# A change to a kernel

A Trainium2 kernel in raw Bass. Each change is traced through the code before it is run; then its result is given, and at the end why.

## The inputs

The reference program's inputs, by name, type and shape:

~~~text
x: float32 [32, 128, 256]
ctx_1024: float32 [32, 128, 256]
mask_BxS2_ik0: int32 [32, 128]
g_xattn: float32 [2]
g_ffn: float32 [2]
L0_xattn_W_Q: float32 [256, 256]
L0_xattn_b_Q: float32 [256]
L0_xattn_W_K: float32 [256, 256]
L0_xattn_b_K: float32 [256]
L0_xattn_W_V: float32 [256, 256]
L0_xattn_b_V: float32 [256]
L0_xattn_W_O: float32 [256, 256]
L0_xattn_b_O: float32 [256]
L0_ffn_router_w: float32 [256, 8]
L0_ffn_router_b: float32 [8]
L0_ffn_W1: float32 [8, 256, 1024]
L0_ffn_b1: float32 [8, 1024]
L0_ffn_W2: float32 [8, 1024, 256]
L0_ffn_b2: float32 [8, 256]
L1_xattn_Wq: float32 [256, 256]
L1_xattn_Wk: float32 [256, 256]
L1_xattn_Wv: float32 [256, 256]
L1_ffn_router_w: float32 [8, 256]
L1_ffn_w_gate: float32 [8, 512, 256]
L1_ffn_w_up: float32 [8, 512, 256]
L1_ffn_w_down: float32 [8, 256, 512]
~~~

## The kernel

This version passes the check below. Parts that the changes do not touch are left out, as marked.

~~~python
from contextlib import ExitStack
import numpy as np
import concourse.bass as bass
from concourse import mybir
F32 = mybir.dt.float32
F32R = mybir.dt.float32r
I32 = mybir.dt.int32
U32 = mybir.dt.uint32
ACT = mybir.ActivationFunctionType
ALU = mybir.AluOpType
AX = mybir.AxisListType
B, S, D, NH, DK = 32, 128, 256, 16, 16
T = B * S
E = 8
F0, F1 = 1024, 512
G = 4
NG = B // G
TS = 256
REG = T + TS
NT = (2 * T - E) // TS + E
ROW = D + 1
W0N = 2 * F0 + 8 * D + 8
W1N = 2 * 2 * F1 + 4 * D
EPS = 1e-5
JIT = 0.02
MAGIC = 0x5F3759DF
NEG_L, NEG_R = 320000.0, 3125.0
NPB, NPT = 3, 3
SHIFT = ((0, 0, 0, 0), (0, 0, 0, 0))
C_ID, C_UT, C_ONE, C_CAUS = 0, 128, 256, 384
C_IOTA = 512
C_REG = C_IOTA + 32
C_LT = C_REG + 32
C_TILE = C_LT + 64
C_TOK = C_TILE + NT - E
C_PAD = C_TOK + 2 * B
NC_ = C_PAD + ROW
def constants():
# ... lines 39 to 44 left out
    c[:, C_IOTA:C_IOTA + 32] = np.tile(np.arange(E), G)
    c[:, C_REG:C_REG + 32] = np.tile(np.arange(E) * REG, G)
# ... lines 47 to 53 left out
class Mark:
    def __init__(self, sem, keys, step=1):
        self.sem, self.step, self.n = sem, step, 0
        self.keys = [k if isinstance(k, tuple) else (k,) for k in keys]
        self.value = {k: (i + 1) * step for i, k in enumerate(self.keys)}
    def __getitem__(self, key):
        return self.sem, self.value[key if isinstance(key, tuple) else (key,)]
    def __call__(self, *key):
        assert self.keys[self.n] == key, (self.sem.name, key, self.keys[self.n])
        self.n += 1
        return self.sem, self.step
class Chain:
    def __init__(self, sem):
        self.sem, self.n = sem, 0
    def up(self):
        self.n += 1
        return self.sem, 1
    @property
    def now(self):
        return self.sem, self.n
class Once:
    def __init__(self, eng):
        self.eng, self.been = eng, {}
    def wait_ge(self, sem, n):
        if n > self.been.get(sem.name, 0):
            self.eng.wait_ge(sem, n)
            self.been[sem.name] = n
class Part:
    def __init__(self, g, lo, hi):
        self.g, self.lo, self.hi, self.n, self.key = g, lo, hi, hi - lo, (g, lo)
        self.js, self.bs = slice(lo, hi), slice(g * G + lo, g * G + hi)
        self.e0 = 16 * g + 4 * hi + 8
        late = g == NG - 1
        self.lt = (self.e0 + 4, self.e0 + 5)
        self.e1 = self.e0 + 6
        (self.max, self.index, self.sel, self.gates, self.exp, self.gates2, self.rk, self.rank, self.rows, self.scatter) = (
            self.e1 + k for k in ((1, 1, 1, 1, 1, 2, 2, 3, 3, 3) if late else (1, 2, 2, 3, 3, 4, 3, 4, 5, 6)))
PARTS = [Part(g, 0, G) for g in range(NG - 1)] + [Part(NG - 1, 0, G - 1), Part(NG - 1, G - 1, G)]
NU = 4 * B
FIRST, LAST = -21, 147
X0, Q0, K0, V0 = (6, 7), (8, 9), (0, 2), (10, 11)
def grp(s, k):
    g, m = divmod(s - k + 16, 16)
    return g if m == 0 and 0 <= g < NG else None
def bat(s, k):
    b, m = divmod(s - k, 4)
    return b if m == 0 and 0 <= b < B else None
def program(nc, A):
    ctx = ExitStack()
    with ctx:
        def sb(name, shape, dt=F32):
            return ctx.enter_context(nc.sbuf_tensor(name, shape, dt))
        def mark(name, keys, step=1):
            return Mark(ctx.enter_context(nc.semaphore(name)), keys, step)
        def chain(name):
            return Chain(ctx.enter_context(nc.semaphore(name)))
        xs_d = [nc.dram_tensor(n, (E * REG, ROW), F32, kind="Internal").ap() for n in ("xs_scr", "xs1_scr")]
        ys_d = [nc.dram_tensor(n, (2 * T, D), F32, kind="Internal").ap() for n in ("ys_scr", "ys1_scr")]
        cst = sb("cst", [128, NC_])
        X = sb("X", [128, B, D])
        KXR = sb("KXR", [128, 2 * 4096], F32R)
        PTR = sb("PTR", [128, 4096], F32R)
        VA = sb("VA", [128, 3, 2, NH, 17])
        WR = sb("WR", [128, 4, 2, 2, D], F32R)
        QR = sb("QR", [128, 2, 2, 2, 512], F32R)
# ... lines 119 to 121 left out
        XR = sb("XR", [128, 2, G, ROW])
        OT = sb("OT", [128, 2, 2, 2, 128], F32R)
        U4 = sb("U4", [128, 4 * ROW + 4 * D + 4])
        MK = sb("MK", [128, 2, G, 128], F32R)
        IR = sb("IR", [128, 128], F32R)
        rw = sb("rw", [128, 2, 2, E])
        rb = sb("rb", [128, E])
        bqk = sb("bqk", [128, 3, 2])
# ... lines 130 to 140 left out
        LG = sb("LG", [128, G, E])
# ... lines 142 to 144 left out
        MM = sb("MM", [128, 2, G, E])
        SEL = sb("SEL", [128, G, E])
        rt = sb("rt", [128, 8, G, E])
        RK = sb("RK", [128, 2, G, E])
        PX = sb("PX", [128, G, E])
        PM = sb("PM", [128, 2, G, E])
        PF = sb("PF", [128, 2, G])
        PI = sb("PI", [128, 2, 2, G], I32)
        GA = sb("GA", [128, 2, 2, B])
        GT = sb("GT", [128, 2, 2, B])
        CR = sb("CR", [128, B + 1, E])
# ... lines 156 to 162 left out
        KX = KXR[:, :].rearrange("p (r z m h k) -> p r z m h k", r=2, z=2, m=2, h=8)
        KXF = KXR[:, :].bitcast(F32).rearrange("p (r n) -> p r n", r=2)
        XS = QR[:, 0, :, 0, :]
        WH = KXR[:, 0:4096]
        WL = KXR[:, 4096:8192]
        HS = [v.rearrange("p (z f n) -> p z f n", z=2, f=8) for v in (PTR[:, 0:4096], WR[:, :, :, :, :].rearrange("p w z t n -> p (w z t n)"))]
        XT = PTR[:, 0:2048].rearrange("p (z t n) -> p z t n", z=2, t=2)
        CT = PTR[:, 2048:4096].rearrange("p (z t n) -> p z t n", z=2, t=2)
        XRf = XR[:, :, :, :].rearrange("p k g d -> p (k g d)")
        b2s = XRf[:, 6 * D:8 * D].rearrange("p (r d) -> p r d", r=2)
        WS = XRf[:, 0:8 * D].rearrange("p (w t n) -> p w t n", w=4, t=2)
        KT = U1[:, 0:4096].bitcast(F32R).rearrange("p (r b z m k) -> p r b z m k", r=2, b=G, z=2, m=2)
        LT = U2[:, 0:1024].rearrange("p (t n) -> p t n", t=2)
        XN = U2[:, 1024:2048].rearrange("p (g d) -> p g d", g=G)
        XR2 = U2[:, 2048:2048 + 2 * G * ROW].rearrange("p (k g d) -> p k g d", k=2, g=G)
        CX = U2[:, 2048:4096].rearrange("p (r t n) -> p r t n", r=2, t=2)
        PB = U3[:, 0:1536].rearrange("p (r h k) -> p r h k", r=3, h=4)
        PT = U3[:, 1536:3072].rearrange("p (r h k) -> p r h k", r=3, h=4)
        MI = U3[:, 3072:3584].bitcast(I32).rearrange("p (g k) -> p g k", g=G)
        MF = U3[:, 3584:4096].rearrange("p (g k) -> p g k", g=G)
        HB = U3[:, 0:4096].rearrange("p (r f n) -> p r f n", r=2, f=8)
        YF = [u[:, i * 2048:(i + 1) * 2048].rearrange("p (k g d) -> p k g d", k=2, g=G) for u in (U1, U2, U3) for i in range(2)]
        YL = U4[:, 0:8 * D].rearrange("p (r k d) -> p r k d", r=4, k=2)
        ON = U4[:, 4 * D:6 * D].rearrange("p (r d) -> p r d", r=2)
        xt = U4[:, 0:4 * ROW].rearrange("p (r a d) -> p r a d", r=2, a=2)
        yo = U4[:, 4 * ROW:4 * ROW + 4 * D].rearrange("p (r a d) -> p r a d", r=2, a=2)
        PS = [ctx.enter_context(nc.psum_tensor(f"ps{i}", [128, 512], F32)) for i in range(8)]
        SB_, PTB, OB, BK, BO_, HBK, YB, XB = PS[0:3], PS[3:5], PS[5], PS[6], PS[7], PS[0:4], PS[4:6], PS[6:8]
        ident = cst[:, C_ID:C_ID + 128]
        oview = A["out"].rearrange("b s d -> s b d")
        xin = A["x"].rearrange("b s d -> s b d")
        def xr(g):
            return XR if g < NG - 1 else XR2
        LL = range(2)
# ... lines 197 to 228 left out
        m_s, m_t, m_av = (mark(n, units) for n in ("m_s", "m_t", "m_av"))
        m_xt, m_q, m_k, m_v = (mark(n, gt2) for n in ("m_xt", "m_q", "m_k", "m_v"))
        m_ot, m_op = mark("m_ot", range(B)), mark("m_op", range(B))
        m_lt, m_lg, m_rk = mark("m_lt", prt2), mark("m_lg", prts), mark("m_rk", prts)
        v_mx, a_p, a_pt = (mark(n, units) for n in ("v_mx", "a_p", "a_pt"))
        a_xt, v_xt, a_q, v_q, a_k, v_k, a_v = (mark(n, gt2) for n in ("a_xt", "v_xt", "a_q", "v_q", "a_k", "v_k", "a_v"))
# ... lines 235 to 242 left out
        v_rs2, a_xr, p_tok, v_lg, v_sel, v_ga1, a_gx, v_ga, v_rk, v_pi = (
            mark(n, prts) for n in ("v_rs2", "a_xr", "p_tok", "v_lg", "v_sel", "v_ga1", "a_gx", "v_ga", "v_rk", "v_pi"))
        v_xr = mark("v_xr", prts)
        a_lt = mark("a_lt", prt2)
# ... lines 247 to 257 left out
        v_c, p_c = chain("v_c"), chain("p_c")
        def w_cols(L, wb, n):
            nf, o2 = NFs[L], (2 * F0, 4 * F1)[L]
            if n < 2:
                fw = (F0, F1)[L] // 2
                return wb[:, 0:o2].rearrange("p (q f) -> p q f", q=o2 // (2 * fw))[:, :, n * fw:(n + 1) * fw]
            half = nf * D // 2
            return wb[:, o2 + (n - 2) * half:o2 + (n - 1) * half]
        def w_raw(L, n):
            if n < 2:
                return U1[:, n * 1024:(n + 1) * 1024].rearrange("p (q f) -> p q f", q=(2, 4)[L])
            return U1[:, n * 1024:n * 1024 + NFs[L] * D // 2]
        def uses_bk(L):
            out = []
            for s in range(FIRST, LAST):
                for name, at, empty in (("xt", X0, v_xt), ("q", Q0, v_q), ("k", K0, v_k), ("v", V0, a_v)):
                    for n in range(2):
                        if (g := grp(s, at[n])) is not None:
                            out.append(((name, g, n), empty[L, g, n]))
                for p in PARTS:
                    for t in range(2):
                        if s == p.lt[t]:
                            out.append((("lt", p.key, t), a_lt[(L,) + p.key + (t,)]))
                    if s == p.e1:
                        out.append((("lg", p.key), v_lg[(L,) + p.key]))
                    if s == p.rk:
                        out.append((("rk", p.key), v_rk[(L,) + p.key]))
            return out
        before = {}
        for L in LL:
            uses = uses_bk(L)
            for (_, empty), (use, _) in zip(uses, uses[1:]):
                before[(L,) + use] = empty
        def bank_free(w, *use):
            if use in before:
                w.wait_ge(*before[use])
        def banks_out(w, L):
            w.wait_ge(*a_p[L, NU - 1])
            w.wait_ge(*a_pt[L, NU - 1])
            w.wait_ge(*v_on[L, B - 1])
            w.wait_ge(*a_v[L, NG - 1, 1])
            w.wait_ge(*v_rk[(L,) + PARTS[-1].key])
            if L == 0:
                w.wait_ge(*v_xup[0, B - 1])
        def experts_out(w, L):
            w.wait_ge(*m_dn[L, NT - 1, 1])
            w.wait_ge(*m_y[L][L, NT - 1, 1])
            w.wait_ge(*v_h[L, NT - 1, 3])
            w.wait_ge(*p_w3[L, NT - 1])
            w.wait_ge(*d_fy[(NT - 1) % 2][L, NT - 1, 1])
            w.wait_ge(*d_fy[NT % 2][L, NT - 2, 1])
        def three(e, o, left, right, first, done):
            (wh, wl), (xh, xl) = left, right
            e.matmul(o, wh, xh, start=first, stop=False)
            e.matmul(o, wh, xl, start=False, stop=False)
            return e.matmul(o, wl, xh, start=False, stop=done)
        def pe_proj(e, L, wi, src, m):
            ms = slice(m * 128, m * 128 + 128)
            for t in range(2):
                ins = three(e, BK[:, :], (WR[:, wi, 0, t, ms], WR[:, wi, 1, t, ms]), (src[:, 0, t], src[:, 1, t]), t == 0, t == 1)
            return ins
        def pe_attention(e, w, L):
            if L == 1:
                experts_out(w, 0)
            for s in range(FIRST, LAST):
# ... lines 323 to 346 left out
                for t in range(2):
                    if (g := grp(s, X0[t])) is not None:
                        w.wait_ge(*v_ln1[L, g])
                        bank_free(w, L, "xt", g, t)
                        for j in range(G):
                            ins = e.transpose(BK[:, j * 128:(j + 1) * 128], XN[:, j, t * 128:(t + 1) * 128], ident)
                        ins.then_inc(*m_xt(L, g, t))
                for m in range(2):
                    if (g := grp(s, Q0[m])) is not None:
                        w.wait_ge(*s_wl[L, 0])
                        w.wait_ge(*v_xt[L, g, 1])
                        bank_free(w, L, "q", g, m)
                        pe_proj(e, L, 0, XT, m).then_inc(*m_q(L, g, m))
                for m in range(2):
                    if (g := grp(s, K0[m])) is not None:
                        w.wait_ge(*s_wl[L, 1])
                        w.wait_ge(*p_ct[L, g])
                        bank_free(w, L, "k", g, m)
                        pe_proj(e, L, 1, CT, m).then_inc(*m_k(L, g, m))
                for h in range(2):
                    if (g := grp(s, V0[h])) is not None:
                        w.wait_ge(*s_wl[L, 2])
                        bank_free(w, L, "v", g, h)
                        for j in range(2):
                            bs = slice((2 * h + j) * 128, (2 * h + j + 1) * 128)
                            for t in range(2):
                                ins = three(e, BK[:, j * 256:(j + 1) * 256], (CT[:, 0, t, bs], CT[:, 1, t, bs]),
                                            (WR[:, 2, 0, t], WR[:, 2, 1, t]), t == 0, t == 1)
                        ins.then_inc(*m_v(L, g, h))
                if L == 0 and s == 1:
# ... lines 377 to 392 left out
                for p in PARTS:
                    k = (L,) + p.key
                    for t in range(2):
                        if s == p.lt[t]:
                            w.wait_ge(*v_xr[k])
                            bank_free(w, L, "lt", p.key, t)
                            for j in range(p.lo, p.hi):
                                ins = e.transpose(BK[:, j * 128:(j + 1) * 128], xr(p.g)[:, 0, j, t * 128:(t + 1) * 128], ident)
                            ins.then_inc(*m_lt(*k, t))
                    if s == p.e1:
                        w.wait_ge(*a_lt[k + (1,)])
                        bank_free(w, L, "lg", p.key)
                        for j in range(p.lo, p.hi):
                            for t in range(2):
                                ins = e.matmul(BK[:, j * E:(j + 1) * E], LT[:, t, j * 128:(j + 1) * 128], rw[:, L, t, :], start=t == 0, stop=t == 1)
                        ins.then_inc(*m_lg(*k))
                    if s == p.rk:
                        w.wait_ge(*v_sel[k])
                        bank_free(w, L, "rk", p.key)
                        sv = SEL[:, p.js].rearrange("p g e -> p (g e)")
                        e.matmul(BK[:, 0:p.n * E], cst[:, C_UT:C_UT + 128], sv, start=True, stop=True)
                        e.matmul(BK[:, 32:32 + p.n * E], cst[:, C_ONE:C_ONE + 128], sv, start=True, stop=True).then_inc(*m_rk(*k))
                if 0 <= s - 2 < NU:
                    i = s - 2
                    b, m, z = i // 4, (i // 2) % 2, i % 2
                    g, j = b // G, b % G
                    v = (2 * g + j // 2) % 3
                    w.wait_ge(*a_pt[L, i])
                    w.wait_ge(*a_v[L, g, j // 2])
                    if i % 4 == 0 and b:
                        w.wait_ge(*v_on[L, b - 1])
# ... lines 424 to 427 left out
        def pe_turn_x(e, w, L, i):
            bank = XB[i % 2]
            w.wait_ge(*d_fx[i % 2][L, i])
            if i >= 2:
                w.wait_ge(*v_x[L, i - 2])
            for t in range(2):
                for a in range(2):
                    ins = e.transpose(bank[:, t * 256 + a * 128:t * 256 + (a + 1) * 128], xt[:, i % 2, a, t * 128:(t + 1) * 128], ident)
            ins.then_inc(*m_x(L, i))
# ... lines 437 to 449 left out
        def pe_down(e, w, L, i):
            nf, o2 = NFs[L], (2 * F0, 4 * F1)[L]
            if i:
                w.wait_ge(*m_y[L][L, i - 1, 1])
            for f in range(nf):
                w.wait_ge(*v_h[L, i, f if L else f // 2])
                w.wait_ge(*l_w[2 + 2 * f // nf][L, i])
                for a in range(2):
                    hs, c = slice(a * 128, a * 128 + 128), o2 + f * D
                    ins = three(e, YB[a][:, 0:D], (HS[i % 2][:, 0, f, hs], HS[i % 2][:, 1, f, hs]), (WH[:, c:c + D], WL[:, c:c + D]), f == 0, f == nf - 1)
                if f % (nf // 2) == nf // 2 - 1:
                    ins.then_inc(*m_dn(L, i, 2 * f // nf))
        def pe_experts(e, w, L):
            banks_out(w, L)
            pe_turn_x(e, w, L, 0)
            for i in range(NT):
                pe_up(e, w, L, i)
                if i + 1 < NT:
                    pe_turn_x(e, w, L, i + 1)
                if i:
                    pe_down(e, w, L, i - 1)
            pe_down(e, w, L, NT - 1)
        def act_attention(e, w, L):
# ... lines 473 to 478 left out
            for i in range((4, 3)[L]):
                if i == 0:
                    w.wait_ge(*s_wq[L])
                e.activation(WR[:, i, 0], WS[:, i], ACT.Copy).then_inc(*s_wh(L, i))
            for s in range(FIRST, LAST):
                if 0 <= s + 2 < NU:
# ... lines 485 to 491 left out
                if 0 <= s < NU:
                    i = s
                    w.wait_ge(*m_t[L, i])
                    if i >= 3:
                        w.wait_ge(*m_av[L, i - 3])
                    e.activation(PT[:, i % 3].rearrange("p h k -> p (h k)"), PTB[i % 2][:, :], ACT.Copy).then_inc(*a_pt(L, i))
                if (g := grp(s, -2)) is not None:
                    w.wait_ge(*d_ctx[g % 2][L, g])
                    if g:
                        w.wait_ge(*m_v[L, g - 1, 1])
                    e.activation(CT[:, 0], CX[:, g % 2], ACT.Copy).then_inc(*a_ct(L, g))
                for t in range(2):
                    if (g := grp(s, X0[t])) is not None:
                        w.wait_ge(*m_xt[L, g, t])
                        if g:
                            w.wait_ge(*m_q[L, g - 1, 1])
                        e.activation(XT[:, 0, t], BK[:, :], ACT.Copy).then_inc(*a_xt(L, g, t))
                for m in range(2):
                    if (g := grp(s, Q0[m])) is not None:
                        w.wait_ge(*m_q[L, g, m])
                        if g >= 2:
                            w.wait_ge(*m_s[L, 16 * (g - 1) - 1])
                        if L == 0:
                            w.wait_ge(*s_bq[0])
                            ins = e.activation(QR[:, g % 2, 0, m], BK[:, :], ACT.Identity, bias=bqk[:, 0, m:m + 1])
                        else:
                            ins = e.activation(QR[:, g % 2, 0, m], BK[:, :], ACT.Copy)
                        ins.then_inc(*a_q(L, g, m))
                for m in range(2):
                    if (g := grp(s, K0[m])) is not None:
                        w.wait_ge(*m_k[L, g, m])
                        bank4 = BK[:, :].rearrange("p (b k) -> p b k", b=G)
                        if g >= 2 and m == 0:
                            for b in range((g - 1) * G - 2, (g - 1) * G):
                                w.wait_ge(*d_k[b % 2][L, b, 7])
# ... lines 527 to 532 left out
                for h in range(2):
                    if (g := grp(s, V0[h])) is not None:
                        n = 2 * g + h
                        w.wait_ge(*m_v[L, g, h])
                        w.wait_ge(*s_va[0])
                        if n >= 3:
                            w.wait_ge(*m_av[L, 8 * (n - 3) + 7])
                        e.activation(VA[:, n % 3, :, :, 0:16], BK[:, :].rearrange("p (b h d) -> p b h d", b=2, h=NH), ACT.Copy).then_inc(*a_v(L, g, h))
                if L == 0 and (b := bat(s, 7)) is not None:
                    w.wait_ge(*m_ot[b])
                    if b >= 2:
                        w.wait_ge(*m_op[b - 2])
                    e.activation(OT[:, b % 2, 0].rearrange("p t n -> p (t n)"), BO_[:, 0:256], ACT.Copy).then_inc(*a_ot(b))
                for p in PARTS:
                    k, g, js = (L,) + p.key, p.g, p.js
                    if s == p.e0 + 4:
                        w.wait_ge(*v_xr[k])
                        if p.lo == 0 and g:
                            w.wait_ge(*d_sc[(g - 1) % 2][L, g - 1, 0, 1, G - 1])
                        e.activation(xr(g)[:, 1, js, 0:D], xr(g)[:, 0, js, 0:D], ACT.Copy).then_inc(*a_xr(*k))
                    for t in range(2):
                        if s == p.lt[t]:
                            cs = slice(p.lo * 128, p.hi * 128)
                            w.wait_ge(*m_lt[k + (t,)])
                            if p.lo == 0 and g:
                                w.wait_ge(*m_lg[L, g - 1, 0])
                            e.activation(LT[:, t, cs], BK[:, cs], ACT.Copy).then_inc(*a_lt(*k, t))
                    if s == p.exp:
                        if L == 0:
                            w.wait_ge(*v_ga1[k])
# ... lines 563 to 567 left out
        def pad(e, w, L, x):
            w.wait_ge(*v_pd[L])
            v = e.value_load(pdi[0:1, x:x + 1], min_val=0, max_val=E * REG - TS)
            e.dma_start(xs_d[L][bass.ds(v, TS), :].rearrange("(a p) d -> p a d", a=2),
                        cst[:, C_PAD:C_PAD + ROW][:, None, :].to_broadcast([128, 2, ROW])).then_inc(*d_pad[x](L))
        def act_w(e, w, L, i, n):
            w.wait_ge(*d_fw[n][L, i])
            if i:
                w.wait_ge(*(m_h[L, i - 1, 2 * n + 1] if n < 2 else m_dn[L, i - 1, n - 2]))
            e.activation(w_cols(L, WH, n), w_raw(L, n), ACT.Copy).then_inc(*a_w[n](L, i))
        def act_turn_x(e, w, L, i):
            w.wait_ge(*m_x[L, i])
            if i:
                w.wait_ge(*m_h[L, i - 1, 3])
            e.activation(XS[:, 0], XB[i % 2][:, :], ACT.Copy).then_inc(*a_x(L, i))
        def act_y(e, w, i):
            w.wait_ge(*m_dn[1, i, 1])
            if i >= 2:
                w.wait_ge(*d_fy[i % 2][1, i - 2, 1])
            for a in range(2):
                e.activation(yo[:, i % 2, a], YB[a][:, 0:D], ACT.Copy).then_inc(*a_y(1, i, a))
        def act_hidden(e, w, L, i, q):
            r = i % 2
# ... lines 591 to 601 left out
        def act_hidden_high(e, w, L, i, q):
            r = i % 2
            w.wait_ge(*(v_hm[i, q] if L else a_h[0, i, q]))
            if i >= 2:
                w.wait_ge(*m_dn[L, i - 2, 1])
            if L == 0:
                ins = e.activation(HS[r][:, 0, 2 * q:2 * q + 2], HB[:, r, 2 * q:2 * q + 2], ACT.Copy)
            else:
                ins = e.activation(HS[r][:, 0, q], HBK[q][:, 256:512], ACT.Copy)
            ins.then_inc(*a_hh(L, i, q))
# ... lines 612 to 643 left out
        def dve_rsqrt_start(e, w, r, js):
            v = rs[:, r, 0, js]
            w.wait_ge(*v_c.now)
            e.tensor_scalar(v, mv[:, r, js, 1], EPS, None, ALU.add).then_inc(*v_c.up())
            w.wait_ge(*v_c.now)
            e.tensor_scalar(rsi[:, r, 0, js], v.bitcast(I32), 1, None, ALU.arith_shift_right).then_inc(*v_c.up())
            w.wait_ge(*v_c.now)
            return e.tensor_scalar(rsi[:, r, 1, js], rsi[:, r, 0, js], -1.0, float(MAGIC), ALU.mult, ALU.add)
# ... lines 652 to 666 left out
        def dve_rests(e, w, L, s):
            for t in range(2):
                if (g := grp(s, X0[t])) is not None:
                    w.wait_ge(*a_xt[L, g, t])
                    e.tensor_tensor(XT[:, 1, t], BK[:, :], XT[:, 0, t].bitcast(F32), ALU.subtract).then_inc(*v_xt(L, g, t))
            for m in range(2):
                if (g := grp(s, Q0[m])) is not None:
                    w.wait_ge(*a_q[L, g, m])
                    hi, lo = QR[:, g % 2, 0, m].bitcast(F32), QR[:, g % 2, 1, m]
                    if L == 0:
                        ins = e.scalar_tensor_tensor(lo, BK[:, :], bqk[:, 0, m:m + 1], hi, ALU.add, ALU.subtract)
                    else:
                        ins = e.tensor_tensor(lo, BK[:, :], hi, ALU.subtract)
                    ins.then_inc(*v_q(L, g, m))
            for m in range(2):
                if (g := grp(s, K0[m])) is not None:
                    w.wait_ge(*a_k[L, g, m])
                    bank4 = BK[:, :].rearrange("p (b k) -> p b k", b=G)
                    hi, lo = KT[:, g % 2, :, 0, m].bitcast(F32), KT[:, g % 2, :, 1, m]
                    if L == 0:
                        ins = e.scalar_tensor_tensor(lo, bank4, bqk[:, 1, m:m + 1], hi, ALU.add, ALU.subtract)
# ... lines 688 to 690 left out
            if L == 0 and (b := bat(s, 7)) is not None:
                w.wait_ge(*a_ot[b])
                oh, ol = (OT[:, b % 2, z].rearrange("p t n -> p (t n)") for z in range(2))
                e.tensor_tensor(ol, BO_[:, 0:256], oh.bitcast(F32), ALU.subtract).then_inc(*v_ot(b))
            if L == 0 and (b := bat(s, 9)) is not None:
                w.wait_ge(*m_op[b])
                w.wait_ge(*p_xb[b])
                e.scalar_tensor_tensor(X[:, b], BO_[:, 0:256], th[:, 0:1], X[:, b], ALU.mult, ALU.add).then_inc(*v_xup(0, b))
            for p in PARTS:
                if s == p.e1:
                    k = (L,) + p.key
                    w.wait_ge(*m_lg[k])
                    lb = BK[:, p.lo * E:p.hi * E].rearrange("p (g e) -> p g e", g=p.n)
                    if L == 0:
                        ins = e.tensor_tensor(LG[:, p.js], lb, rb[:, None, :].to_broadcast([128, p.n, E]), ALU.add)
                    else:
                        ins = e.tensor_copy(LG[:, p.js], lb)
                    ins.then_inc(*v_lg(*k))
                if s == p.rk:
                    k = (L,) + p.key
                    w.wait_ge(*m_rk[k])
                    w.wait_ge(*v_c.now)
                    e.tensor_copy(RK[:, :, 0:p.n], BK[:, 0:64].rearrange("p (z g e) -> p z g e", z=2, g=G)[:, :, 0:p.n]).then_inc(*v_rk(*k))
        def dve_max(e, w, L, p):
            w.wait_ge(*v_lg[(L,) + p.key])
            for j in range(p.lo, p.hi):
                e.max(m8[:, j], LG[:, j]).then_inc(*v_c.up())
        def dve_index(e, w, L, p):
            w.wait_ge(*v_c.now)
            for j in range(p.lo, p.hi):
                e.max_index(i8[:, j], m8[:, j], LG[:, j]).then_inc(*v_c.up())
            w.wait_ge(*v_c.now)
            e.tensor_copy(i8f[:, :, p.js].rearrange("p k g -> p g k"), i8[:, p.js, 0:2]).then_inc(*v_c.up())
        def dve_sel(e, w, L, p):
            js, n = p.js, p.n
            w.wait_ge(*v_c.now)
            io = cst[:, C_IOTA:C_IOTA + n * E].rearrange("p (g e) -> p g e", g=n)
            for z in range(2):
                e.tensor_tensor(MM[:, z, js], io, i8f[:, z, js, None].to_broadcast([128, n, E]), ALU.is_equal).then_inc(*v_c.up())
            w.wait_ge(*v_c.now)
            if p.lo == 0 and p.g:
                w.wait_ge(*m_rk[L, p.g - 1, 0])
            e.tensor_tensor(SEL[:, js], MM[:, 0, js], MM[:, 1, js], ALU.add).then_inc(*v_sel(L, *p.key))
        def dve_gates(e, w, L, p):
            k, js, n = (L,) + p.key, p.js, p.n
            if L == 0:
                e.tensor_tensor(rt[:, 0, js, 0], m8[:, js, 1], m8[:, js, 0], ALU.subtract).then_inc(*v_ga1(*k))
                return
            e.tensor_scalar(rt[:, 0, js], LG[:, js], -1.0, None, ALU.mult).then_inc(*v_c.up())
# ... lines 740 to 742 left out
            for z in range(2):
                vb = m8[:, js, z:z + 1].to_broadcast([128, n, E])
                a, f = rt[:, 1 + 3 * z, js], rt[:, 2 + 3 * z, js]
                e.tensor_tensor(a, LG[:, js], vb, ALU.subtract).then_inc(*v_c.up())
                e.tensor_tensor(f, rt[:, 0, js], vb, ALU.max).then_inc(*v_c.up())
                w.wait_ge(*v_c.now)
# ... lines 749 to 758 left out
        def dve_gates2(e, w, L, p):
            k, js = (L,) + p.key, p.js
            w.wait_ge(*a_gx[k])
            if L == 0:
                e.tensor_scalar(rt[:, 2, js, 0], rt[:, 1, js, 0], 1.0, None, ALU.add).then_inc(*v_c.up())
                w.wait_ge(*v_c.now)
                e.reciprocal(GA[:, 0, 0, p.bs], rt[:, 2, js, 0]).then_inc(*v_c.up())
                w.wait_ge(*v_c.now)
                e.tensor_tensor(GA[:, 0, 1, p.bs], GA[:, 0, 0, p.bs], rt[:, 1, js, 0], ALU.mult).then_inc(*v_c.up())
                return
            for z in range(2):
# ... lines 770 to 773 left out
                w.wait_ge(*v_c.now)
                e.reciprocal(GA[:, 1, z, p.bs], rt[:, 7, js, z]).then_inc(*v_c.up())
        def dve_rank(e, w, L, p):
            k = (L,) + p.key
            w.wait_ge(*v_c.now)
            w.wait_ge(*s_th[0])
            e.tensor_scalar(GT[:, L, :, p.bs], GA[:, L, :, p.bs], th[:, 2 + L:3 + L], None, ALU.mult).then_inc(*v_ga(*k))
            w.wait_ge(*v_rk[k])
            for j in range(p.n):
                b = p.bs.start + j
                w.wait_ge(*v_c.now)
                e.tensor_tensor(CR[:, b + 1], CR[:, b], RK[:, 1, j], ALU.add).then_inc(*v_c.up())
        def dve_rows(e, w, L, p):
            k, js, n = (L,) + p.key, p.js, p.n
            w.wait_ge(*v_c.now)
            e.tensor_tensor(PX[:, js], RK[:, 0, 0:n], CR[:, p.bs], ALU.add).then_inc(*v_c.up())
            w.wait_ge(*v_c.now)
            e.tensor_tensor(PX[:, js], PX[:, js], cst[:, C_REG:C_REG + n * E].rearrange("p (g e) -> p g e", g=n), ALU.add).then_inc(*v_c.up())
            w.wait_ge(*v_c.now)
            for z in range(2):
# ... lines 794 to 800 left out
        def dve_attention(e, w, L):
            if L == 0:
                w.wait_ge(*d_w[7])
                e.tensor_scalar(bqk[:, 0, :], bqk[:, 0, :], -0.25, None, ALU.mult).then_inc(*s_bq(0))
                e.tensor_scalar(IR[:, :], ident, NEG_L, None, ALU.mult).then_inc(*s_ir(0))
            else:
                experts_out(w, 0)
                w.wait_ge(*d_w2[2])
            e.tensor_scalar(WS[:, 0], WS[:, 0], -0.25, None, ALU.mult).then_inc(*s_wq(L))
            for i in range((4, 3)[L]):
                w.wait_ge(*s_wh[L, i])
                if i == 0:
                    w.wait_ge(*s_wq[L])
                e.tensor_tensor(WR[:, i, 1], WS[:, i], WR[:, i, 0].bitcast(F32), ALU.subtract).then_inc(*s_wl(L, i))
            e.memset(CR[:, 0], 0.0).then_inc(*v_c.up())
            for s in range(FIRST, LAST):
# ... lines 817 to 822 left out
                if (b := bat(s, 6)) is not None:
# ... lines 824 to 831 left out
                    e.tensor_tensor(ON[:, b % 2].rearrange("p (h d) -> p h d", h=NH), o[:, :, 0:16],
                                    rec[:, b % 2, :, None].to_broadcast([128, NH, 16]), ALU.mult).then_inc(*v_on(L, b))
                    if L == 1:
                        w.wait_ge(*v_on[1, b])
# ... lines 836 to 876 left out
                if L == 0 and s == 1:
                    e.tensor_copy(ON[:, 0].rearrange("p (t n) -> p t n", t=2), bqk[:, 2, :, None].to_broadcast([128, 2, 128])).then_inc(*s_bo(0))
                if L == 0 and s == 2:
                    w.wait_ge(*s_bomm[0])
                    e.tensor_tensor(bo[:, :], bo[:, :], BO_[:, 0:D], ALU.add).then_inc(*v_c.up())
                    w.wait_ge(*v_c.now)
                    w.wait_ge(*s_th[0])
# ... lines 884 to 962 left out
        def low_w(e, w, L, i, n):
            w.wait_ge(*a_w[n][L, i])
            hi = w_cols(L, WH, n).bitcast(F32)
            e.tensor_tensor(w_cols(L, WL, n), w_raw(L, n), hi, ALU.subtract).then_inc(*l_w[n](L, i))
        def dve_turn_x(e, w, L, i):
            w.wait_ge(*a_x[L, i])
            e.tensor_tensor(XS[:, 1], XB[i % 2][:, :], XS[:, 0].bitcast(F32), ALU.subtract).then_inc(*v_x(L, i))
            if i >= 4:
                w.wait_ge(*d_fy[i % 2][L, i - 4, 1])
            e.tensor_copy(xi[:, i % 4], xt[:, i % 2, :, D]).then_inc(*v_xi(L, i))
        def dve_y(e, w, i):
            w.wait_ge(*m_dn[0, i, 1])
            w.wait_ge(*d_b2[i % 2][i])
            if i >= 2:
                w.wait_ge(*d_fy[i % 2][0, i - 2, 1])
            for a in range(2):
                e.tensor_tensor(yo[:, i % 2, a], YB[a][:, 0:D], b2s[:, i % 2], ALU.add).then_inc(*v_y(0, i, a))
        def dve_hidden(e, w, L, i, q):
            w.wait_ge(*a_hh[L, i, q])
            high, low = HS[i % 2][:, 0].bitcast(F32), HS[i % 2][:, 1]
            if L == 0:
                ins = e.tensor_tensor(low[:, 2 * q:2 * q + 2], HB[:, i % 2, 2 * q:2 * q + 2], high[:, 2 * q:2 * q + 2], ALU.subtract)
            else:
                ins = e.tensor_tensor(low[:, q], HBK[q][:, 256:512], high[:, q], ALU.subtract)
            ins.then_inc(*v_h(L, i, q))
        def dve_gated(e, w, i, q):
            w.wait_ge(*a_h[1, i, q])
            up = HBK[q][:, 256:512]
            e.tensor_tensor(up, HB[:, i % 2, q], up, ALU.mult).then_inc(*v_hm(i, q))
# ... lines 992 to 1055 left out
        def pool_y(e, w, L, i):
            r = i % 2
            w.wait_ge(*v_xi[L, i])
            if i:
                w.wait_ge(*d_fy[1 - r][L, i - 1, 1])
            for a in range(2):
                w.wait_ge(*m_y[L][L, i, a])
                e.indirect_dma_start(ys_d[L], bass.IndirectOffsetOnAxis(ap=xi[:, i % 4, a:a + 1], axis=0), yo[:, r, a, :], None,
                                     bounds_check=2 * T - 1, oob_is_err=False).then_inc(*d_fy[r](L, i, a))
        def pool_experts(e, w, L):
            low_w(e, w, L, 0, 0)
            for i in range(NT):
                if i:
                    low_w(e, w, L, i - 1, 3)
                if i >= 2:
                    pool_y(e, w, L, i - 2)
                if i + 1 < NT:
                    low_w(e, w, L, i + 1, 0)
            low_w(e, w, L, NT - 1, 3)
            for i in (NT - 2, NT - 1):
                pool_y(e, w, L, i)
        def sp_expert(e, w, L, i):
            if i < E:
                return i
            w.wait_ge(*v_tl[L])
            return e.value_load(tvi[0:1, 0, i - E:i - E + 1], min_val=0, max_val=E - 1)
        def sp_fetch(e, w, L, i, n, v):
            if i:
                w.wait_ge(*l_w[n][L, i - 1])
            src = A[("wpack0", "wpack1")[L]][bass.ds(v, 1)].rearrange("e p n -> p (e n)")
            e.dma_start(w_raw(L, n), w_cols(L, src, n)).then_inc(*d_fw[n](L, i))
        def sp_fetch_b1(e, w, i, v):
            if i >= 2:
                w.wait_ge(*a_h[0, i - 2, 3])
            e.dma_start(b1s[:, i % 2], A["wpack0"][bass.ds(v, 1)].rearrange("e p n -> p (e n)")[:, 2 * F0 + 8 * D:W0N]).then_inc(*d_b1[i % 2](i))
# ... lines 1091 to 1104 left out
        def sp_fetch_b2(e, w, i, v):
            if i >= 2:
                w.wait_ge(*v_y[0, i - 2, 1])
            e.dma_start(b2s[:, i % 2], A["L0_ffn_b2"][bass.ds(v, 1)].rearrange("e n -> (e n)").partition_broadcast(128)).then_inc(*d_b2[i % 2](i))
        def sp_load_x(e, g):
            e.dma_start(X[:, g * G:(g + 1) * G, :], xin[:, g * G:(g + 1) * G, :]).then_inc(*d_x[g](g))
# ... lines 1111 to 1193 left out
        def _(e):
            w = Once(e)
            for L in LL:
                sp_attention(e, w, L)
                sp_experts(e, w, L)
            experts_out(w, 1)
            ysv = ys_d[1].rearrange("(k b p) d -> p k b d", k=2, p=128)
            for g in range(NG):
                if g >= 6:
                    w.wait_ge(*v_yf[g - 6])
                for k in range(2):
                    e.dma_start(YF[g % 6][:, k], ysv[:, k, g * G:(g + 1) * G]).then_inc(*d_yf[g % 6](g, k))
        @block.gpsimd
        def _(e):
            w = Once(e)
            for L in LL:
                pool_attention(e, w, L)
                pool_experts(e, w, L)
        @block.scalar
        def _(e):
            w = Once(e)
            for L in LL:
                act_attention(e, w, L)
                act_experts(e, w, L)
            for g in range(NG):
                w.wait_ge(*v_yf[g])
                e.dma_start(oview[:, g * G:(g + 1) * G, :], X[:, g * G:(g + 1) * G, :]).then_inc(*d_out(g))
            w.wait_ge(*d_out[NG - 1])
# ... lines 1222 to 1238 left out
        def _(e):
            w = Once(e)
            for L in LL:
                pe_attention(e, w, L)
                pe_experts(e, w, L)
def kernel(**inputs):
# ... lines 1245 to 1249 left out
    def rows(w):
        e, k, n = w.shape
        return w.reshape(e, k // 128, 128, n).transpose(0, 2, 1, 3).reshape(e, 128, -1)
    def flip(w):
        return w.transpose(0, 2, 1)
# ... lines 1255 to 1270 left out
    for n, a in data.items():
        a = _np.ascontiguousarray(a)
        arrays[f"in_{n}"] = a
        aps[n] = nc.dram_tensor(f"in_{n}", a.shape, _mybir.dt.from_np(a.dtype), kind="ExternalInput").ap()
    aps["out"] = nc.dram_tensor("out_0", (B, S, D), _mybir.dt.float32, kind="ExternalOutput").ap()
# ... lines 1276 to 1279 left out
~~~

## The check

Each version is built for the chip and then run in the instruction-level simulator with its race detector on. The run must end, and the outputs must be finite and agree with the reference within bounds. A version can fail by a data race, a semaphore race, a deadlock, NaN or inf, wrong values, a read of memory that it has not written, or a refusal by the build. The simulator fills memory that was never written with NaN and refuses most reads of bytes that still belong to an earlier tile.

## Change 1, to the kernel above

~~~diff
--- before.py
+++ after.py
@@ -283,11 +283,13 @@
                     if s == p.rk:
                         out.append((("rk", p.key), v_rk[(L,) + p.key]))
             return out
-        before = {}
+        before, place = {}, {}
         for L in LL:
-            uses = uses_bk(L)
-            for (_, empty), (use, _) in zip(uses, uses[1:]):
+            uses, nb = uses_bk(L), L + 1
+            for (_, empty), (use, _) in zip(uses, uses[nb:]):
                 before[(L,) + use] = empty
+            for n, (use, _) in enumerate(uses):
+                place[(L,) + use] = (BK, BO_)[n % nb]
         def bank_free(w, *use):
             if use in before:
                 w.wait_ge(*before[use])
@@ -297,6 +299,7 @@
             w.wait_ge(*v_on[L, B - 1])
             w.wait_ge(*a_v[L, NG - 1, 1])
             w.wait_ge(*v_rk[(L,) + PARTS[-1].key])
+            w.wait_ge(*v_lg[(L,) + PARTS[-1].key])
             if L == 0:
                 w.wait_ge(*v_xup[0, B - 1])
         def experts_out(w, L):
@@ -311,10 +314,10 @@
             e.matmul(o, wh, xh, start=first, stop=False)
             e.matmul(o, wh, xl, start=False, stop=False)
             return e.matmul(o, wl, xh, start=False, stop=done)
-        def pe_proj(e, L, wi, src, m):
+        def pe_proj(e, L, bank, wi, src, m):
             ms = slice(m * 128, m * 128 + 128)
             for t in range(2):
-                ins = three(e, BK[:, :], (WR[:, wi, 0, t, ms], WR[:, wi, 1, t, ms]), (src[:, 0, t], src[:, 1, t]), t == 0, t == 1)
+                ins = three(e, bank[:, :], (WR[:, wi, 0, t, ms], WR[:, wi, 1, t, ms]), (src[:, 0, t], src[:, 1, t]), t == 0, t == 1)
             return ins
         def pe_attention(e, w, L):
             if L == 1:
@@ -348,21 +351,22 @@
                     if (g := grp(s, X0[t])) is not None:
                         w.wait_ge(*v_ln1[L, g])
                         bank_free(w, L, "xt", g, t)
+                        bank = place[L, "xt", g, t]
                         for j in range(G):
-                            ins = e.transpose(BK[:, j * 128:(j + 1) * 128], XN[:, j, t * 128:(t + 1) * 128], ident)
+                            ins = e.transpose(bank[:, j * 128:(j + 1) * 128], XN[:, j, t * 128:(t + 1) * 128], ident)
                         ins.then_inc(*m_xt(L, g, t))
                 for m in range(2):
                     if (g := grp(s, Q0[m])) is not None:
                         w.wait_ge(*s_wl[L, 0])
                         w.wait_ge(*v_xt[L, g, 1])
                         bank_free(w, L, "q", g, m)
-                        pe_proj(e, L, 0, XT, m).then_inc(*m_q(L, g, m))
+                        pe_proj(e, L, place[L, "q", g, m], 0, XT, m).then_inc(*m_q(L, g, m))
                 for m in range(2):
                     if (g := grp(s, K0[m])) is not None:
                         w.wait_ge(*s_wl[L, 1])
                         w.wait_ge(*p_ct[L, g])
                         bank_free(w, L, "k", g, m)
-                        pe_proj(e, L, 1, CT, m).then_inc(*m_k(L, g, m))
+                        pe_proj(e, L, place[L, "k", g, m], 1, CT, m).then_inc(*m_k(L, g, m))
                 for h in range(2):
                     if (g := grp(s, V0[h])) is not None:
                         w.wait_ge(*s_wl[L, 2])
@@ -370,7 +374,7 @@
                         for j in range(2):
                             bs = slice((2 * h + j) * 128, (2 * h + j + 1) * 128)
                             for t in range(2):
-                                ins = three(e, BK[:, j * 256:(j + 1) * 256], (CT[:, 0, t, bs], CT[:, 1, t, bs]),
+                                ins = three(e, place[L, "v", g, h][:, j * 256:(j + 1) * 256], (CT[:, 0, t, bs], CT[:, 1, t, bs]),
                                             (WR[:, 2, 0, t], WR[:, 2, 1, t]), t == 0, t == 1)
                         ins.then_inc(*m_v(L, g, h))
                 if L == 0 and s == 1:
@@ -397,21 +401,21 @@
                             w.wait_ge(*v_xr[k])
                             bank_free(w, L, "lt", p.key, t)
                             for j in range(p.lo, p.hi):
-                                ins = e.transpose(BK[:, j * 128:(j + 1) * 128], xr(p.g)[:, 0, j, t * 128:(t + 1) * 128], ident)
+                                ins = e.transpose(place[L, "lt", p.key, t][:, j * 128:(j + 1) * 128], xr(p.g)[:, 0, j, t * 128:(t + 1) * 128], ident)
                             ins.then_inc(*m_lt(*k, t))
                     if s == p.e1:
                         w.wait_ge(*a_lt[k + (1,)])
                         bank_free(w, L, "lg", p.key)
                         for j in range(p.lo, p.hi):
                             for t in range(2):
-                                ins = e.matmul(BK[:, j * E:(j + 1) * E], LT[:, t, j * 128:(j + 1) * 128], rw[:, L, t, :], start=t == 0, stop=t == 1)
+                                ins = e.matmul(place[L, "lg", p.key][:, j * E:(j + 1) * E], LT[:, t, j * 128:(j + 1) * 128], rw[:, L, t, :], start=t == 0, stop=t == 1)
                         ins.then_inc(*m_lg(*k))
                     if s == p.rk:
                         w.wait_ge(*v_sel[k])
                         bank_free(w, L, "rk", p.key)
                         sv = SEL[:, p.js].rearrange("p g e -> p (g e)")
-                        e.matmul(BK[:, 0:p.n * E], cst[:, C_UT:C_UT + 128], sv, start=True, stop=True)
-                        e.matmul(BK[:, 32:32 + p.n * E], cst[:, C_ONE:C_ONE + 128], sv, start=True, stop=True).then_inc(*m_rk(*k))
+                        e.matmul(place[L, "rk", p.key][:, 0:p.n * E], cst[:, C_UT:C_UT + 128], sv, start=True, stop=True)
+                        e.matmul(place[L, "rk", p.key][:, 32:32 + p.n * E], cst[:, C_ONE:C_ONE + 128], sv, start=True, stop=True).then_inc(*m_rk(*k))
                 if 0 <= s - 2 < NU:
                     i = s - 2
                     b, m, z = i // 4, (i // 2) % 2, i % 2
@@ -505,7 +509,7 @@
                         w.wait_ge(*m_xt[L, g, t])
                         if g:
                             w.wait_ge(*m_q[L, g - 1, 1])
-                        e.activation(XT[:, 0, t], BK[:, :], ACT.Copy).then_inc(*a_xt(L, g, t))
+                        e.activation(XT[:, 0, t], place[L, "xt", g, t][:, :], ACT.Copy).then_inc(*a_xt(L, g, t))
                 for m in range(2):
                     if (g := grp(s, Q0[m])) is not None:
                         w.wait_ge(*m_q[L, g, m])
@@ -513,14 +517,14 @@
                             w.wait_ge(*m_s[L, 16 * (g - 1) - 1])
                         if L == 0:
                             w.wait_ge(*s_bq[0])
-                            ins = e.activation(QR[:, g % 2, 0, m], BK[:, :], ACT.Identity, bias=bqk[:, 0, m:m + 1])
+                            ins = e.activation(QR[:, g % 2, 0, m], place[L, "q", g, m][:, :], ACT.Identity, bias=bqk[:, 0, m:m + 1])
                         else:
-                            ins = e.activation(QR[:, g % 2, 0, m], BK[:, :], ACT.Copy)
+                            ins = e.activation(QR[:, g % 2, 0, m], place[L, "q", g, m][:, :], ACT.Copy)
                         ins.then_inc(*a_q(L, g, m))
                 for m in range(2):
                     if (g := grp(s, K0[m])) is not None:
                         w.wait_ge(*m_k[L, g, m])
-                        bank4 = BK[:, :].rearrange("p (b k) -> p b k", b=G)
+                        bank4 = place[L, "k", g, m][:, :].rearrange("p (b k) -> p b k", b=G)
                         if g >= 2 and m == 0:
                             for b in range((g - 1) * G - 2, (g - 1) * G):
                                 w.wait_ge(*d_k[b % 2][L, b, 7])
@@ -537,7 +541,7 @@
                         w.wait_ge(*s_va[0])
                         if n >= 3:
                             w.wait_ge(*m_av[L, 8 * (n - 3) + 7])
-                        e.activation(VA[:, n % 3, :, :, 0:16], BK[:, :].rearrange("p (b h d) -> p b h d", b=2, h=NH), ACT.Copy).then_inc(*a_v(L, g, h))
+                        e.activation(VA[:, n % 3, :, :, 0:16], place[L, "v", g, h][:, :].rearrange("p (b h d) -> p b h d", b=2, h=NH), ACT.Copy).then_inc(*a_v(L, g, h))
                 if L == 0 and (b := bat(s, 7)) is not None:
                     w.wait_ge(*m_ot[b])
                     if b >= 2:
@@ -556,7 +560,7 @@
                             w.wait_ge(*m_lt[k + (t,)])
                             if p.lo == 0 and g:
                                 w.wait_ge(*m_lg[L, g - 1, 0])
-                            e.activation(LT[:, t, cs], BK[:, cs], ACT.Copy).then_inc(*a_lt(*k, t))
+                            e.activation(LT[:, t, cs], place[L, "lt", p.key, t][:, cs], ACT.Copy).then_inc(*a_lt(*k, t))
                     if s == p.exp:
                         if L == 0:
                             w.wait_ge(*v_ga1[k])
@@ -668,20 +672,20 @@
             for t in range(2):
                 if (g := grp(s, X0[t])) is not None:
                     w.wait_ge(*a_xt[L, g, t])
-                    e.tensor_tensor(XT[:, 1, t], BK[:, :], XT[:, 0, t].bitcast(F32), ALU.subtract).then_inc(*v_xt(L, g, t))
+                    e.tensor_tensor(XT[:, 1, t], place[L, "xt", g, t][:, :], XT[:, 0, t].bitcast(F32), ALU.subtract).then_inc(*v_xt(L, g, t))
             for m in range(2):
                 if (g := grp(s, Q0[m])) is not None:
                     w.wait_ge(*a_q[L, g, m])
-                    hi, lo = QR[:, g % 2, 0, m].bitcast(F32), QR[:, g % 2, 1, m]
+                    hi, lo, bank = QR[:, g % 2, 0, m].bitcast(F32), QR[:, g % 2, 1, m], place[L, "q", g, m]
                     if L == 0:
-                        ins = e.scalar_tensor_tensor(lo, BK[:, :], bqk[:, 0, m:m + 1], hi, ALU.add, ALU.subtract)
+                        ins = e.scalar_tensor_tensor(lo, bank[:, :], bqk[:, 0, m:m + 1], hi, ALU.add, ALU.subtract)
                     else:
-                        ins = e.tensor_tensor(lo, BK[:, :], hi, ALU.subtract)
+                        ins = e.tensor_tensor(lo, bank[:, :], hi, ALU.subtract)
                     ins.then_inc(*v_q(L, g, m))
             for m in range(2):
                 if (g := grp(s, K0[m])) is not None:
                     w.wait_ge(*a_k[L, g, m])
-                    bank4 = BK[:, :].rearrange("p (b k) -> p b k", b=G)
+                    bank4 = place[L, "k", g, m][:, :].rearrange("p (b k) -> p b k", b=G)
                     hi, lo = KT[:, g % 2, :, 0, m].bitcast(F32), KT[:, g % 2, :, 1, m]
                     if L == 0:
                         ins = e.scalar_tensor_tensor(lo, bank4, bqk[:, 1, m:m + 1], hi, ALU.add, ALU.subtract)
@@ -700,7 +704,7 @@
                 if s == p.e1:
                     k = (L,) + p.key
                     w.wait_ge(*m_lg[k])
-                    lb = BK[:, p.lo * E:p.hi * E].rearrange("p (g e) -> p g e", g=p.n)
+                    lb = place[L, "lg", p.key][:, p.lo * E:p.hi * E].rearrange("p (g e) -> p g e", g=p.n)
                     if L == 0:
                         ins = e.tensor_tensor(LG[:, p.js], lb, rb[:, None, :].to_broadcast([128, p.n, E]), ALU.add)
                     else:
@@ -710,7 +714,7 @@
                     k = (L,) + p.key
                     w.wait_ge(*m_rk[k])
                     w.wait_ge(*v_c.now)
-                    e.tensor_copy(RK[:, :, 0:p.n], BK[:, 0:64].rearrange("p (z g e) -> p z g e", z=2, g=G)[:, :, 0:p.n]).then_inc(*v_rk(*k))
+                    e.tensor_copy(RK[:, :, 0:p.n], place[L, "rk", p.key][:, 0:64].rearrange("p (z g e) -> p z g e", z=2, g=G)[:, :, 0:p.n]).then_inc(*v_rk(*k))
         def dve_max(e, w, L, p):
             w.wait_ge(*v_lg[(L,) + p.key])
             for j in range(p.lo, p.hi):
~~~

### Trace

1. Hunks in diff order.
 - `before, place`: for each layer `nb = L + 1`; `before` pairs a use with the empty mark `nb` uses back; `place` maps each use to `(BK, BO_)[n % nb]`. Layer 0 therefore keeps PS[6]; layer 1 alternates PS[6] and PS[7].
 - `banks_out`: adds a wait on `v_lg` of the last part.
 - `pe_proj`: takes a `bank` argument.
 - PE: xt, q, k, v, lt, lg and rk write `place[...]`.
 - ACT: xt, q, k, v and lt read `place[...]`.
 - DVE: xt, q, k, lg and rk read `place[...]`.

2. Keys and names. `place[(L,) + use]` with `use = ("lt", p.key, t)` gives `(L, "lt", p.key, t)`, the key that PE and ACT look up. For xt it is `(L, "xt", g, t)`; for lg and rk it is `(L, "lg", p.key)` and `(L, "rk", p.key)`. All match. `BK` and `BO_` are bound on the PS line, before the loop. Each printed `pe_proj` call passes the bank as third argument. In the k branches `bank4` keeps its name, so the left-out branch tails (527-532, 688-690) can still use it; their text is not visible.

3. Does the order of `uses_bk` equal PE's order, so that "two uses back" is the previous tenant of the same bank? Per step `uses_bk` lists xt, q, k, v, then for each part lt, lg, rk. PE runs the same sequence. Layer 1's first trips: `K0[0]=0` gives g=0 at s=-16, so use 0 is k0 in BK. `K0[1]=2` gives s=-14, use 1, k1 in BO_. xt0 at s=-10 is use 2, in BK, and waits `v_k[1,0,0]`; xt1 at s=-9 is use 3, in BO_, and waits `v_k[1,0,1]`. Then q0 (s=-8) waits `v_xt[1,0,0]` and q1 waits `v_xt[1,0,1]`. The parity is consistent throughout, since n-2 and n always share a bank.

4. Is each empty mark the last reader of its bank? xt, q and k are read by ACT and then by DVE; DVE first waits `a_xt`, `a_q` or `a_k`, and the empty mark is the DVE one. v and lt are read by ACT only, with marks `a_v` and `a_lt`. lg and rk are read by DVE only, with marks `v_lg` and `v_rk`. The page on PSUM in the Trainium skill says two engines on one bank and quadrant at once collide, even two readers. Here readers of one use are chained and a new writer waits for the last, so simultaneous accesses fall on different banks.

5. Is BO_ free at the start of layer 1? Its other roles are layer 0's ot/op, guarded by `if L == 0`, whose marks run over `range(B)` with no layer index, and XB[1] in the experts. NT = (8192-8)//256 + 8 = 39, so the last XB[1] use in layer 0 is i=37. ACT reads it for `a_x`, then DVE for `v_x[0,37]`. PE opens layer 1 with `experts_out(w, 0)`, which waits `v_h[0,38,3]`. The DVE queue is strict FIFO, but does turn 37 precede hidden 38 there? That loop is left out; the data chain, the up-projection of XS into the hidden values, points the same way. The two-use gap at the beginning, where k0 and k1 have no `before`, is covered by this wait. The left-out lines 377-392 begin under `L == 0`; the rest cannot be checked.

6. At the other end of layer 1, the last part has e0 = 16·7+4·4+8 = 136, lt at 140 and 141, e1 = 142, rk = 144. Part (7,0) has e1 = 138 and rk = 140. At s=140 the list has rk of (7,0), then lt0 of (7,3); both places agree. The final two uses are lg at 142 and rk at 144, one in each bank. `banks_out` waits `v_rk` and now `v_lg` of that part, so `pe_turn_x` 0 and 1 find both banks drained. Earlier tenants were waited for through `before`.

7. The weaker wait removes serialisation; did any SBUF buffer live on it?
 - XT: ACT waits `m_q[L, g-1, 1]` before rewriting; DVE follows `a_xt`; PE q waits `v_xt[L,g,1]`.
 - CT: ACT waits `m_v[L, g-1, 1]`; PE k waits `p_ct`; v follows k on PE.
 - QR: ACT waits `m_s[L, 16*(g-1)-1]` from g=2.
 - VA: ACT waits `m_av[L, 8*(n-3)+7]`.
 - LT: PE lg waits `a_lt[k + (1,)]` explicitly; ACT waits `m_lg[L, g-1, 0]` before the next group. Part (7,3) writes columns 384-511, whose former reader, group 6, was already waited for by part (7,0).
 - SEL: DVE waits `m_rk[L, p.g-1, 0]`; PE rk waits `v_sel`.
 - LG and RK: DVE fills them after `m_lg` and `m_rk`.
Every one is held by its own wait.

8. Accumulation bits. The Trainium skill's PSUM page says a first matmul clears the bits of its whole bank on the written quadrants. In lg each j group is finished before the next opens, and rk's two products each start and stop alone. Moving a whole use to PS[7] leaves this intact; no second open group shares a bank.

9. Deadlock and semaphores. A wait on use n-2 is already implied in the old chain by the wait on n-1, so no new cycle arises. PE, ACT and DVE program order is unchanged, so `Mark` assertions and each semaphore's single-engine increments hold. `Once` skips only values already waited for. The new `v_lg` wait precedes `v_rk` on DVE and is reachable.

10. Operands: ACT and DVE may read fp32 PSUM, DVE has one PSUM input per instruction, and PS[7] has the shape of PS[6]. The riskiest new access is k1 of layer 1 writing BO_ at s=-14, closed by `experts_out(w, 0)` together with the layer 0 guards; at the far end the `v_rk` wait in `banks_out` closes it. No fault was found in the printed lines, so a pass is expected, with some risk left in unseen BO_ users.

Verdict before the run: it passes the check (chance of passing: 91 in 100).

### Result

The version passed the check. It also gave the right result on a Trainium2 chip.

## Why change 1 passed

A near version failed with a data race:

~~~text
PsumBankConflict: PSUM bank conflict (core 0): DVE READ(ps5) and the earlier PE WRITE(ps5) both use PSUM bank 5, partitions 0-31, and nothing orders them: the earlier instruction is PE instruction #573 and engine DVE is only synchronized with PE instructions through #560.
Prior Instruction I-21078 :  PE Matmult out=[dt.float32@ps5_set+288:[[512, 128], [1, 8]]] in=[dt.float32@rw_set+8:[[32, 128], [1, 8]], dt.float32@U2_set+768:[[4104, 128], [1, 128]]] start_tensor_calc=False stop_tensor_calc=True tile_size=(128, 128) tile_position=(0, 0) 
[cut]
~~~

From that version to this one (the hunks that bear on the fault; 3 others are left out):

~~~diff
--- before.py
+++ after.py
@@ -189,5 +189,4 @@
         PS = [ctx.enter_context(nc.psum_tensor(f"ps{i}", [128, 512], F32)) for i in range(8)]
         SB_, PTB, OB, BK, BO_, HBK, YB, XB = PS[0:3], PS[3:5], PS[5], PS[6], PS[7], PS[0:4], PS[4:6], PS[6:8]
-        OL, OR = OB[:, 272:304], OB[:, 304:368]
         ident = cst[:, C_ID:C_ID + 128]
         oview = A["out"].rearrange("b s d -> s b d")
@@ -280,4 +279,8 @@
                         if s == p.lt[t]:
                             out.append((("lt", p.key, t), a_lt[(L,) + p.key + (t,)]))
+                    if s == p.e1:
+                        out.append((("lg", p.key), v_lg[(L,) + p.key]))
+                    if s == p.rk:
+                        out.append((("rk", p.key), v_rk[(L,) + p.key]))
             return out
         before, place = {}, {}
@@ -404,17 +406,15 @@
                     if s == p.e1:
                         w.wait_ge(*a_lt[k + (1,)])
-                        if p is not PARTS[0]:
-                            w.wait_ge(*v_lg[(L,) + PARTS[PARTS.index(p) - 1].key])
+                        bank_free(w, L, "lg", p.key)
                         for j in range(p.lo, p.hi):
                             for t in range(2):
-                                ins = e.matmul(OL[:, j * E:(j + 1) * E], LT[:, t, j * 128:(j + 1) * 128], rw[:, L, t, :], start=t == 0, stop=t == 1)
+                                ins = e.matmul(place[L, "lg", p.key][:, j * E:(j + 1) * E], LT[:, t, j * 128:(j + 1) * 128], rw[:, L, t, :], start=t == 0, stop=t == 1)
                         ins.then_inc(*m_lg(*k))
                     if s == p.rk:
                         w.wait_ge(*v_sel[k])
-                        if p is not PARTS[0]:
-                            w.wait_ge(*v_rk[(L,) + PARTS[PARTS.index(p) - 1].key])
+                        bank_free(w, L, "rk", p.key)
                         sv = SEL[:, p.js].rearrange("p g e -> p (g e)")
-                        e.matmul(OR[:, 0:p.n * E], cst[:, C_UT:C_UT + 128], sv, start=True, stop=True)
-                        e.matmul(OR[:, 32:32 + p.n * E], cst[:, C_ONE:C_ONE + 128], sv, start=True, stop=True).then_inc(*m_rk(*k))
+                        e.matmul(place[L, "rk", p.key][:, 0:p.n * E], cst[:, C_UT:C_UT + 128], sv, start=True, stop=True)
+                        e.matmul(place[L, "rk", p.key][:, 32:32 + p.n * E], cst[:, C_ONE:C_ONE + 128], sv, start=True, stop=True).then_inc(*m_rk(*k))
                 if 0 <= s - 2 < NU:
                     i = s - 2
~~~

Each bank use must wait for the last reader of the previous tenant in the same bank. In layer 1 PE writes alternate `BK` and `BO_`, so `uses[nb:]` with `nb = 2` pairs each use with the one two back. This works because `uses_bk` lists the uses in PE's issue order, `lg` and `rk` included, and `bank_free(w, L, "lg", p.key)` waits for that earlier mark.

The near version took `lg` and `rk` out of the ring. It put them in `OL, OR = OB[:, 272:304], OB[:, 304:368]`, in `PS[5]`, and guarded them only by the previous part's `v_lg` or `v_rk`. The message names the PE write `ps5_set+288` with `rw_set+8` and `U2_set+768`: the layer 0 logits matmul, t=1, j=2 (272 + 16 = 288). The message says DVE read bank 5 while synchronized only through PE #560, before #573. The read is likely the attention output in `OB`: the reader of the logits waits `m_lg`. The line that forms `o` is left out. Disjoint columns give no protection. The skill's PSUM page makes the bank and quadrant the unit of conflict, and the message agrees.

Here `place[L, "lg", p.key]` keeps logits out of `OB`, and every use that `uses_bk` lists goes through `before`, save the first `nb` uses of each layer; `ot`, `op` and `XB` are tenants outside it. The version passed the simulator and gave the right result on a chip; no chip run of the near version is shown.

The trace in hindsight. The forecast was right. Steps 3 and 4 decided it: list order equals PE order, each empty mark is the last reader's, and the wait is `nb` uses back (one in layer 0, two in layer 1), for `lg` and `rk` too. Step 10 ranked layer 1's k1 write to `BO_` as riskiest; the near run shows a different place, logits in a bank with a reader outside the ring. Step 5 was incomplete: its list of `BO_` users omits the printed DVE read `e.tensor_tensor(bo[:, :], bo[:, :], BO_[:, 0:D], ALU.add)`; it stands under `if L == 0 and s == 2`, so the step's conclusion about layer 1 holds. Step 5's order of `v_x[0,37]` before `v_h[0,38,3]` rested on left-out lines, and step 2 left the unseen `bank4` tails open. The pass supports both for the schedule that ran, without showing the lines.

To carry over. When a PSUM use moves to another bank, check that its wait covers the last reader of every other tenant of that whole bank, not just of its own columns, and that the list of tenants follows the PE's issue order.
